# A change to a kernel

A Trainium2 kernel in raw Bass. Each change is traced through the code before it is run; then its result is given, and at the end why.

## The inputs

From the reference program:

~~~python
kernel_name = 'mk_hybrid_d1_jaxref_r4_6d0092'
~~~

The reference program's inputs, by name, type and shape:

~~~text
L0_attn_a_x: float32 [16, 512, 256]
L0_attn_a_Wq: float32 [256, 256]
L0_attn_a_Wk: float32 [256, 256]
L0_attn_a_Wv: float32 [256, 256]
L0_attn_a_Wo: float32 [256, 256]
L0_attn_b_Wq: float32 [8, 256, 32]
L0_attn_b_bq: float32 [8, 32]
L0_attn_b_Wk: float32 [8, 256, 32]
L0_attn_b_bk: float32 [8, 32]
L0_attn_b_Wv: float32 [8, 256, 32]
L0_attn_b_bv: float32 [8, 32]
L0_attn_b_Wc2q: float32 [8, 32, 8]
L0_attn_b_bc2q: float32 [8, 8]
L0_attn_b_Wo: float32 [256, 256]
L0_attn_b_bo: float32 [256]
L0_attn_b_g1: float32 [256]
L0_attn_b_beta1: float32 [256]
L0_attn_b_g2: float32 [256]
L0_attn_b_beta2: float32 [256]
L0_attn_b_W1: float32 [256, 1024]
L0_attn_b_b1: float32 [1024]
L0_attn_b_Wm: float32 [1024, 8]
L0_attn_b_bm: float32 [8]
L0_attn_b_Wqo: float32 [8, 1024]
L0_attn_b_bqo: float32 [1024]
L0_attn_b_W2: float32 [1024, 256]
L0_attn_b_b2: float32 [256]
L0_ffn_w_gate: float32 [704, 256]
L0_ffn_w_up: float32 [704, 256]
L0_ffn_w_down: float32 [256, 704]
~~~

## The kernel

This version passes the check below. Parts that the changes do not touch are left out, as marked.

~~~python
import concourse.bass as bass
from concourse import mybir
from contextlib import ExitStack
FP32 = mybir.dt.float32
FP16 = mybir.dt.float16
FP32R = mybir.dt.float32r
ALU = mybir.AluOpType
ACT = mybir.ActivationFunctionType
AX = mybir.AxisListType
P = 128
SEQS, SEQ, H = 16, 512, 256
TILES = SEQ // P
KC = H // P
# ... lines 14 to 16 left out
def wait(eng, sem, value):
    if not isinstance(value, int) or value > 0:
        eng.wait_ge(sem, value)
A_GROUPS = 16
A_AFTER_SWITCH = 12
A_STRIDE = 22
# ... lines 23 to 25 left out
A_NARROW = A_REST + P
A_WIDE = P + (TILES - 1) * A_NARROW
# ... lines 28 to 45 left out
def attention_a(nc, s_passed, xs, ident, consts, x_in, w_q, w_k, w_v, w_o, masks):
    front = len(A_SIDE_FRONT)
    ctx = ExitStack()
    with ctx:
        def sb(name, shape, dt=FP32):
            return ctx.enter_context(nc.sbuf_tensor("a_" + name, shape, dt))
        def pb(name, shape):
            return ctx.enter_context(nc.psum_tensor("a_" + name, shape, FP32))
        def sem(name):
            return ctx.enter_context(nc.semaphore("a_" + name))
# ... lines 56 to 81 left out
        turned = [pb(f"turned{j}", [P, TILES, P]) for j in range(2)]
# ... lines 83 to 103 left out
        s_inv = sem("inverse_sums_ready")
# ... lines 105 to 120 left out
        def part_pieces(job, row):
            if job != "K1":
                return [row[:, 0:SEQ]]
            blocks = row[:, P:A_WIDE].rearrange("p (t w) -> p t w", w=A_NARROW)
# ... lines 125 to 133 left out
        def mask_of(n):
# ... lines 135 to 137 left out
            at = SEQ + (P + (t - 1) * A_NARROW if t else 0)
# ... lines 139 to 160 left out
        def _(sp):
# ... lines 162 to 169 left out
            def place(s, job):
# ... lines 171 to 175 left out
                for b, h in enumerate(((0, 0, 1), (0, 1, 0))[i]):
                    for e in range(2):
                        frm = part[64 * e:64 * e + 64, i, h, 0:(A_WIDE if job == "K1" else SEQ)].bitcast(FP32)
                        at = slice(64 * e + 16 * b, 64 * e + 16 * b + 16)
# ... lines 180 to 184 left out
            def place_rest(s):
# ... lines 186 to 189 left out
                for t in range(TILES - 1):
                    rows = [r for r in range(A_STRIDE - 1, A_FAR * A_STRIDE, A_STRIDE) if r // P == t]
                    at = rows[0] // A_STRIDE
# ... lines 193 to 197 left out
            for dst, src in ((wq, w_q), (wk, w_k), (wv, w_v), (wo, w_o), (mask, masks)):
                sp.dma_start(dst[:], src).then_inc(s_w, 16)
# ... lines 200 to 227 left out
        def _(dve):
# ... lines 229 to 246 left out
            def move_side(s, order, job):
# ... lines 248 to 258 left out
                elif job[0] == "V":
# ... lines 260 to 262 left out
                    for e in range(2):
                        dst = vb[:, c, :, :, :].rearrange("p t j d -> p (t j) d")[:, :, 48 * e:48 * e + 16]
# ... lines 265 to 274 left out
            def mask_max(s, n, j):
# ... lines 276 to 278 left out
                else:
                    wait(dve, s_turn, (s - 1) * 64 + 4 * (n + 14) + j + 1 if not isinstance(s, int) or s else 0)
                dve.sem_inc(s_passed, 1)
                dve.tensor_tensor_reduce(out=probs[:, n % 2, j, 0:keys(n)], in0=mask_of(n), in1=score[j][:, 0:keys(n)],
                                         scale=-1.0, scalar=3.0e38, op0=ALU.add, op1=ALU.min,
                                         accum_out=negmax[:, n, j:j + 1]).then_inc(s_mask, 1)
            def move_turned(s, n, j):
# ... lines 286 to 289 left out
                dve.tensor_copy(pT[:, n % 2, j, 0:t, :], turned[0][:, 0:t, :]).then_inc(s_mv_v, 1)
            def reciprocals(s, c):
                dve.wait_ge(s_prob, s * 64 + 32 * c + 32)
                dve.reciprocal(out=inv_sums[:], in_=sums[:, c, :, :]).then_inc(s_inv, 1)
                dve.wait_ge(s_inv, 2 * s + c + 1)
                src = inv_sums[:].rearrange("p t h -> p (t h)").unsqueeze(2).to_broadcast([P, 8 * TILES, 16])
                dve.tensor_copy(rec[:, c, :, :].rearrange("p t (h d) -> p (t h) d", d=16), src).then_inc(s_rec, 1)
            def move_out(s, c):
                dve.wait_ge(s_rsb, s * 2 + c + 1)
                dve.wait_ge(s_pv, s * 16 + 8 * c + 8)
                dve.tensor_tensor(out=oT[:, c, :], in0=out_acc[:], in1=rsb[:], op=ALU.mult).then_inc(s_o, 1)
# ... lines 301 to 331 left out
        def _(act):
            def move_side(s, order, job):
# ... lines 334 to 336 left out
                if job == "xT0":
                    act.activation(xT[:, 0, :], side[:], ACT.Copy).then_inc(s_free, 1)
# ... lines 339 to 344 left out
                else:
                    s = sequence(s, job)
                    wait(act, s_o, s * 2 + c)
                    act.activation(rsb[:], side[:], ACT.Copy).then_inc(s_rsb, 1)
                    act.wait_ge(s_rsb, s * 2 + c + 1)
                    act.sem_inc(s_free, 1)
            def exps(s, n, j):
                act.wait_ge(s_mask, s * 64 + 4 * n + j + 1)
                c, t, e = group(n)
                if j == 0 and t == 0 and e == 0:
                    wait(act, s_rec, s * 2 + c - 1 if not isinstance(s, int) or s * 2 + c > 1 else 0)
# ... lines 356 to 358 left out
            def move_turned(s, n, j):
# ... lines 360 to 363 left out
                act.activation(pT[:, n % 2, j, 0:t, :], turned[1][:, 0:t, :], ACT.Copy).then_inc(s_mv_a, 1)
# ... lines 365 to 380 left out
        def _(pe):
            mm = nc.tensor.matmul
            def do_side(s, order, job):
# ... lines 384 to 405 left out
                else:
                    pe.wait_ge(s_o, of * 2 + 2)
                    for a in range(2):
                        t = 2 * c + a
                        for k2 in range(KC):
                            m = mm(side[:, a * H:(a + 1) * H], oT[:, k2, t * P:(t + 1) * P], wo[:, k2, :],
                                   start=k2 == 0, stop=k2 == KC - 1)
                m.then_inc(s_job, 1)
            def score_head(s, n, j):
                c, t, e = group(n)
                if n or not isinstance(s, int) or s:
# ... lines 417 to 420 left out
                if narrow(n):
                    at = P + (t - 1) * A_NARROW
                    m = mm(score[j][:, 0:A_NARROW], q, wide_k[0:112, j, at:at + A_NARROW], start=True, stop=True)
                else:
                    m = mm(score[j][:, 0:keys(n)], q, (wide_k if c else stack_k)[0:112, j, 0:keys(n)],
                           start=True, stop=True)
                m.then_inc(s_score, 1)
            def turn_head(s, n, j):
                pe.wait_ge(s_prob, s * 64 + 4 * n + j + 1)
                wait(pe, (s_mv_v, s_mv_a)[j % 2], s * 32 + 2 * n + j // 2)
                for u in range(chunks(n)):
                    rows = A_REST if narrow(n) and u else P
                    m = nc.tensor.transpose(turned[j % 2][0:rows, u, :], chunk(n, probs[:, n % 2, j, :], u), ident[:])
                m.then_inc(s_turn, 1)
            def weigh(s, n):
# ... lines 436 to 444 left out
                for u, value in enumerate(values):
                    for j in range(4):
                        m = mm(out_acc[32 * j:32 * j + 32, t * P:(t + 1) * P], value[:, j, 32 * e:32 * e + 32],
# ... lines 448 to 467 left out
B_HEADS, HD, NQ, FF = 8, 32, 8, 1024
FC = FF // P
CW_SCALE = 20.0 * 0.5 / 32.0 ** 0.5
BLOCK = 16
INNER = 704
XB = TILES * H // 16
IC = -(-INNER // P)
SIXTH = 1.0 / 6.0
SCALE_MIN = 1e-12
TIE_DOWN = 1.0 + 2.0 ** -22
GROW = 2.0 ** 22 * (1.0 - 2.0 ** -10)
FLOOR = 1.5 * 2.0 ** 22
def blocks(ap):
    return ap.rearrange("p (b k) -> p b k", k=BLOCK)
# ... lines 482 to 488 left out
def prepare(nc, ident, wguT, wdT, a, w, front):
    RP = 88
    RT = INNER // RP
    F = RT * H
    ctx = ExitStack()
    with ctx:
        def sb(name, shape, dt=FP32):
            return ctx.enter_context(nc.sbuf_tensor("w_" + name, shape, dt))
        def pb(name, shape):
            return ctx.enter_context(nc.psum_tensor("w_" + name, shape, FP32))
        def sem(name):
            return ctx.enter_context(nc.semaphore("w_" + name))
        items = [("gate", RP, F, a["w_gate"]), ("up", RP, F, a["w_up"]), ("down", P, KC * INNER, a["w_down"])]
# ... lines 502 to 504 left out
        amax = sb("amax", [P, 3, F // BLOCK])
        nscale = sb("nscale", [P, 3, F // BLOCK])
        inv = sb("inv", [P, 3, F // BLOCK])
# ... lines 508 to 523 left out
        bank = [pb(f"bank{i}", [P, SEQ]) for i in range(2)]
        fold = pb("fold", [P, KC, P])
        bias = pb("bias", [P, 16])
        up = pb("up", [P, KC, NQ])
        down = pb("down", [P, H])
        row2 = pb("row2", [P, H])
        row1 = pb("row1", [P, H])
# ... lines 531 to 534 left out
        s_inv = sem("inverse_ready")
        s_u = sem("normalised")
        s_mag = sem("magnitude_ready")
        s_mark = sem("marked")
        s_deq = sem("padding_zeroed_and_dequantised")
        s_turn = sem("turned")
# ... lines 541 to 549 left out
        for c in range(IC):
# ... lines 551 to 556 left out
        def shape(i):
            _, p, f, _ = items[i]
            return slice(0, p), f, f // BLOCK
        block = ctx.enter_context(nc.Block())
        @block.sync
        def _(sp):
            for (n, p, f, src), dst, s in zip(items, raw, s_raw):
                sp.dma_start(dst[:], src).then_inc(s, 16)
            for dst, name in head_loads:
                sp.dma_start(dst[:], a[name]).then_inc(s_heads, 16)
            for dst, name in loads:
                sp.dma_start(dst[:], a[name]).then_inc(s_w, 16)
        @block.gpsimd
        def _(pool):
            def divide(i):
                r, f, nb = shape(i)
                pool.wait_ge(s_inv, i + 1)
                pool.tensor_tensor(out=blocks(u[r, i % 2, 0:f]), in0=blocks(raw[i][:]), in1=spread(inv[r, i, 0:nb], nb),
                                   op=ALU.mult).then_inc(s_u, 1)
            def scale(i):
                r, f, nb = shape(i)
                pool.wait_ge(s_mark, 2 * i + 2)
                pool.tensor_tensor(out=blocks(raw[i][:]), in0=blocks(u[r, i % 2, 0:f]),
                                   in1=spread(nscale[r, i, 0:nb], nb), op=ALU.mult).then_inc(s_deq, 1)
            pool.memset(wdT[:, IC - 1, :], 0.0).then_inc(s_deq, 1)
# ... lines 582 to 584 left out
            scale(0)
            pool.wait_ge(s_deq, 2)
            divide(2)
            scale(1)
            scale(2)
# ... lines 590 to 592 left out
        def _(dve):
            def scales(i):
                r, f, nb = shape(i)
                dve.wait_ge(s_raw[i], 16)
                dve.tensor_reduce(out=amax[r, i, 0:nb], in_=blocks(raw[i][:]), axis=AX.X, op=ALU.max,
                                  apply_absolute_value=True).then_inc(s_v, 1)
                dve.wait_ge(s_v, 3 * i + 1)
                dve.tensor_scalar(out=nscale[r, i, 0:nb], in0=amax[r, i, 0:nb], scalar1=-SIXTH, scalar2=-SCALE_MIN,
                                  op0=ALU.mult, op1=ALU.min).then_inc(s_v, 1)
                dve.wait_ge(s_v, 3 * i + 2)
                dve.tensor_scalar(out=inv[r, i, 0:nb], in0=nscale[r, i, 0:nb], scalar1=-TIE_DOWN, scalar2=None,
                                  op0=ALU.mult).then_inc(s_v, 1)
                dve.wait_ge(s_v, 3 * i + 3)
                dve.reciprocal(out=inv[r, i, 0:nb], in_=inv[r, i, 0:nb]).then_inc(s_inv, 1)
            def mark(i):
                r, f, nb = shape(i)
                x, m = u[r, i % 2, 0:f], mag[r, 0:f]
                dve.wait_ge(s_mag, i + 1)
                dve.scalar_tensor_tensor(out=x, in0=m, scalar=FLOOR, in1=x, op0=ALU.max, op1=ALU.add).then_inc(s_mark, 1)
                dve.wait_ge(s_mark, 2 * i + 1)
                dve.scalar_tensor_tensor(out=x, in0=m, scalar=FLOOR, in1=x, op0=ALU.max,
                                         op1=ALU.subtract).then_inc(s_mark, 1)
            def move(n):
                m, k, half = turns[n]
                dve.wait_ge(s_turn, n + 1)
                if m < 2:
                    at = m * INNER + half * 4 * RP
                    dve.wait_ge(s_hi, n + 1)
                    dve.tensor_tensor(out=wguT[:, 1, k, at:at + 4 * RP], in0=bank[n % 2][:, 0:4 * RP],
                                      in1=wguT[:, 0, k, at:at + 4 * RP], op=ALU.subtract).then_inc(s_moved, 1)
                else:
                    q = min(P, INNER - k * P)
                    dve.tensor_copy(wdT[0:q, k, :], bank[n % 2][0:q, 0:H]).then_inc(s_moved, 1)
# ... lines 626 to 643 left out
            dve.tensor_scalar(out=w["wq"][:], in0=wq_in[:], scalar1=CW_SCALE, scalar2=None, op0=ALU.mult)
            dve.tensor_scalar(out=w["bq"][:], in0=bq_in[:], scalar1=CW_SCALE, scalar2=None, op0=ALU.mult)
# ... lines 646 to 648 left out
            dve.tensor_copy(w["wm"][:], up[:])
# ... lines 650 to 655 left out
        def _(act):
            def magnitude(i):
# ... lines 658 to 661 left out
                act.activation(mag[r, 0:f], u[r, i % 2, 0:f], ACT.Abs, scale=GROW).then_inc(s_mag, 1)
            def high(n):
                m, k, half = turns[n]
                act.wait_ge(s_turn, n + 1)
                at = m * INNER + half * 4 * RP
                act.activation(wguT[:, 0, k, at:at + 4 * RP], bank[n % 2][:, 0:4 * RP], ACT.Copy).then_inc(s_hi, 1)
# ... lines 668 to 677 left out
        def _(pe):
            mm = nc.tensor.matmul
            def turn(n):
# ... lines 681 to 683 left out
                if m < 2:
                    for e in range(4):
                        t = half * 4 + e
                        x = nc.tensor.transpose(bank[n % 2][:, e * RP:(e + 1) * RP],
                                                raw[m][:, t * H + k * P:t * H + (k + 1) * P], ident[0:RP, 0:RP])
                else:
                    q = min(P, INNER - k * P)
                    for e in range(KC):
                        x = nc.tensor.transpose(bank[n % 2][0:q, e * P:(e + 1) * P],
                                                raw[2][:, e * INNER + k * P:e * INNER + k * P + q], ident[:])
                x.then_inc(s_turn, 1)
            def fold_heads():
                for k in range(KC):
                    for i, m in enumerate((wqT, wkT)):
                        for n in range(KC):
                            mm(fold[:, k, i * 64:(i + 1) * 64], m[:, n, k * P:(k + 1) * P], c2q[:, n, :],
                               start=n == 0, stop=n == KC - 1)
                for i, b in enumerate((bq, bk)):
                    for n in range(KC):
                        mm(bias[64 * i:64 * i + 64, 0:1], c2q[:, n, :], b[:, n:n + 1], start=n == 0, stop=n == KC - 1)
                for n in range(KC):
                    mm(row1[:], bv[:, n:n + 1].to_broadcast([P, P]), w["wo"][:, n, :], start=n == 0, stop=n == KC - 1)
            def fold_up():
                for k in range(KC):
                    for n in range(FC):
                        mm(up[:, k, :], w1T[:, n, k * P:(k + 1) * P], wm[:, n, :], start=n == 0, stop=n == FC - 1)
            def fold_down():
                for n in range(FC):
                    mm(bias[:, 8:8 + NQ], b1[:, n:n + 1].to_broadcast([P, P]), wm[:, n, :], start=n == 0, stop=n == FC - 1)
                for n in range(FC):
                    mm(down[0:NQ, :], wqoT[:, n, :], w2[:, n, :], start=n == 0, stop=n == FC - 1)
                for n in range(FC):
                    m = mm(row2[:], bqo[:, n:n + 1].to_broadcast([P, P]), w2[:, n, :], start=n == 0, stop=n == FC - 1)
# ... lines 717 to 726 left out
class XFront:
    LN = 2 * TILES + 2
    def __init__(self, nc, tiles, ctx, tag, s_passed, consts, x_of, loads):
        def sb(name, shape, dt=FP32):
            return tiles.enter_context(nc.sbuf_tensor(f"{tag}_{name}", shape, dt))
        def sem(name):
            return ctx.enter_context(nc.semaphore(f"{tag}_{name}"))
# ... lines 734 to 761 left out
    def pool_norm(self, pool, s):
# ... lines 763 to 767 left out
        pool.tensor_tensor(out=self.shift[:], in0=self.nmean[:], in1=self.rstd[:], op=ALU.mult).then_inc(self.s_rstd, 1)
    def pool_divide(self, pool, s):
        pool.wait_ge(self.s_xinv, s + 1)
        pool.tensor_tensor(out=blocks(self.xu[:]), in0=blocks(self.xh[:]), in1=spread(self.x_inv[:], XB),
                           op=ALU.mult).then_inc(self.s_xu, 1)
    def pool_scale(self, pool, s):
        wait(pool, self.s_xT, 4 * s)
        pool.wait_ge(self.s_xnq, s + 1)
        pool.tensor_tensor(out=blocks(self.xq[:]), in0=blocks(self.x_mark[:]), in1=spread(self.x_nscale[:], XB),
                           op=ALU.mult).then_inc(self.s_xq, 1)
    def vector_norm(self, dve, s):
# ... lines 779 to 788 left out
        dve.tensor_scalar(out=self.nmean[:], in0=self.mv[:, :, 0], scalar1=-1.0, scalar2=None, op0=ALU.mult)
        dve.tensor_scalar(out=self.vare[:], in0=self.mv[:, :, 1], scalar1=LN_EPS, scalar2=None,
                          op0=ALU.add).then_inc(self.s_var, 1)
    def vector_scales(self, dve, s):
        wait(dve, self.s_xq, s)
        dve.wait_ge(self.s_xh, TILES * s + TILES)
        dve.tensor_reduce(out=self.x_amax[:], in_=blocks(self.xh[:]), axis=AX.X, op=ALU.max,
                          apply_absolute_value=True).then_inc(self.s_ln, 1)
        dve.wait_ge(self.s_ln, s * self.LN + 2 * TILES + 1)
        dve.tensor_scalar(out=self.x_nscale[:], in0=self.x_amax[:], scalar1=-SIXTH, scalar2=-SCALE_MIN,
                          op0=ALU.mult, op1=ALU.min)
        dve.tensor_scalar(out=self.x_amax[:], in0=self.x_amax[:], scalar1=SIXTH * TIE_DOWN, scalar2=SCALE_MIN,
                          op0=ALU.mult, op1=ALU.max).then_inc(self.s_ln, 1)
        dve.wait_ge(self.s_ln, s * self.LN + 2 * TILES + 2)
        dve.reciprocal(out=self.x_inv[:], in_=self.x_amax[:]).then_inc(self.s_xinv, 1)
    def vector_round(self, dve, s):
        dve.wait_ge(self.s_xu, s + 1)
        dve.wait_ge(self.s_xmag, s + 1)
        dve.scalar_tensor_tensor(out=self.x_mark[:], in0=self.x_mag[:], scalar=FLOOR, in1=self.xu[:],
                                 op0=ALU.max, op1=ALU.add).then_inc(self.s_xr, 1)
        dve.wait_ge(self.s_xr, s + 1)
        dve.scalar_tensor_tensor(out=self.x_mark[:], in0=self.x_mag[:], scalar=FLOOR, in1=self.x_mark[:],
                                 op0=ALU.max, op1=ALU.subtract).then_inc(self.s_xnq, 1)
    def scalar_standard(self, act, s):
        act.wait_ge(self.s_rstd, 2 * s + 2)
        wait(act, self.s_xu, s)
        for t in range(TILES):
            act.activation(self.xh[:, t * H:(t + 1) * H], self.x_of(s)[:, t, :], ACT.Identity,
                           bias=self.shift[:, t:t + 1], scale=self.rstd[:, t:t + 1]).then_inc(self.s_xh, 1)
    def scalar_magnitude(self, act, s):
        act.wait_ge(self.s_xu, s + 1)
# ... lines 820 to 826 stand in the diff
        def sb(name, shape, dt=FP32):
            return ctx.enter_context(nc.sbuf_tensor(f"{tag}_{name}", shape, dt))
        def pb(name, shape):
            return ctx.enter_context(nc.psum_tensor(f"{tag}_{name}", shape, FP32))
        def sem(name):
            return ctx.enter_context(nc.semaphore(f"{tag}_{name}"))
# ... lines 833 to 839 stand in the diff
        h_mag = sb("h_mag", [P, 2, INNER])
# ... lines 841 to 851 stand in the diff
        s_zero = sem("padding_zeroed")
        s_gate = sem("gate_ready")
        s_up = sem("up_ready")
        s_silu = sem("silu_ready")
        s_hid = sem("hidden_ready")
        s_h = sem("hidden_steps")
        s_hr = sem("hidden_marked")
        s_inv = sem("inverse_ready")
        s_hu = sem("hidden_normalised")
        s_mag = sem("magnitude_ready")
        s_nq = sem("hidden_rounded")
        s_hq = sem("hidden_quantised")
        s_hT = sem("hidden_turned")
        s_hTm = sem("hidden_turned_moved")
# ... lines 866 to 870 left out
        def has(q):
            return not isinstance(q, int) or q < SEQS
# ... lines 873 to 878 left out
        def slots(s):
            first = isinstance(s, int) and s == 0
            last = isinstance(s, int) and s == SEQS - 1
# ... lines 882 to 891 left out
        def _(sp):
# ... lines 893 to 902 left out
            for dst, src in kept:
                sp.dma_start(dst, src).then_inc(s_out, 16)
# ... lines 905 to 915 left out
        def _(pool):
            for i in range(2):
                m = pool.memset(hq[:, i, INNER:IC * P], 0.0)
            m.then_inc(s_zero, 1)
            def divide(s, t):
                T, i = tile(s, t), t % 2
                pool.wait_ge(s_inv, T + 1)
                pool.tensor_tensor(out=blocks(hu[:, i, :]), in0=blocks(hid[:, i, :]), in1=spread(inv[:, i, :], NB),
                                   op=ALU.mult).then_inc(s_hu, 1)
            def scale(s, t):
                T, i = tile(s, t), t % 2
                if not isinstance(T, int) or T >= 2:
                    pool.wait_ge(s_hT, T - 1)
                pool.wait_ge(s_nq, T + 1)
                pool.tensor_tensor(out=blocks(hq[:, i, 0:INNER]), in0=blocks(h_mark[:, i, :]),
                                   in1=spread(nscale[:, t, :], NB), op=ALU.mult).then_inc(s_hq, 1)
            def body(s):
                for n, t, behind in slots(s):
                    if n == 1 and has(s + 1):
                        front.pool_scale(pool, s + 1)
                    if behind(1):
                        scale(*behind(1))
                    if t is not None:
                        divide(s, t)
                    if n == 0 and has(s + 2):
                        front.pool_norm(pool, s + 2)
                    if n == 3 and has(s + 2):
                        front.pool_divide(pool, s + 2)
            front.pool_norm(pool, 1)
            front.pool_divide(pool, 1)
            run(pool, body)
        @block.vector
        def _(dve):
            def front_low(s, t):
                dve.wait_ge(s_xhi, 4 * s + t + 1)
                at = slice(t * P, (t + 1) * P)
                dve.tensor_tensor(out=xqT[:, 1, :, at], in0=xT_bank[:, 0:H].rearrange("p (k c) -> p k c", k=KC),
# ... lines 953 to 976 stand in the diff
                dve.wait_ge(s_mag, T + 1)
                if not isinstance(T, int) or T >= 2:
                    dve.wait_ge(s_hq, T - 1)
                dve.scalar_tensor_tensor(out=h_mark[:, i, :], in0=h_mag[:, i, :], scalar=FLOOR, in1=hu[:, i, :],
                                         op0=ALU.max, op1=ALU.add).then_inc(s_hr, 1)
                dve.wait_ge(s_hr, T + 1)
                dve.scalar_tensor_tensor(out=h_mark[:, i, :], in0=h_mag[:, i, :], scalar=FLOOR, in1=h_mark[:, i, :],
                                         op0=ALU.max, op1=ALU.subtract).then_inc(s_nq, 1)
            def residual(s, t):
                T = tile(s, t)
                dve.wait_ge(s_y, T + 1)
                dve.tensor_tensor(out=front.x_of(s)[:, t, :], in0=y_bank[:, 0:H], in1=front.x_of(s)[:, t, :],
                                  op=ALU.add).then_inc(s_add, 1)
            def body(s):
                for n, t, behind in slots(s):
                    if n < TILES and has(s + (n + 1) // TILES):
                        front_low(s + (n + 1) // TILES if n == 3 else s, (n + 1) % TILES)
                    if t is not None:
                        hidden(s, t)
                    if behind(3):
# ... lines 997 to 1000 left out
                        front.vector_round(dve, s + 1)
                    if n == 3 and has(s + 2):
                        front.vector_scales(dve, s + 2)
                    if behind(1):
                        round_hidden(*behind(1))
            front_low(0, 0)
            front.vector_norm(dve, 1)
            front.vector_scales(dve, 1)
            run(dve, body)
        @block.scalar
        def _(act):
            def front_move(s, t):
                act.wait_ge(front.s_xT, 4 * s + t + 1)
                act.activation(xqT[:, 0, :, t * P:(t + 1) * P], xT_bank[:, 0:H].rearrange("p (k c) -> p k c", k=KC),
                               ACT.Copy).then_inc(s_xhi, 1)
            def do_silu(s, t):
                T = tile(s, t)
# ... lines 1018 to 1025 stand in the diff
                    act.wait_ge(s_nq, T - 1)
                act.wait_ge(s_hu, T + 1)
                act.activation(h_mag[:, t % 2, :], hu[:, t % 2, :], ACT.Abs, scale=GROW).then_inc(s_mag, 1)
            def move_hidden(s, t):
                T = tile(s, t)
                if not isinstance(T, int) or T >= 2:
                    act.wait_ge(s_y, T - 1)
                act.wait_ge(s_hT, T + 1)
                act.activation(hqT[:, t % 2, :], hT_bank[:, 0:IC * P], ACT.Copy).then_inc(s_hTm, 1)
            def body(s):
                for n, t, behind in slots(s):
                    if n < TILES and has(s + (n + 1) // TILES):
                        front_move(s + (n + 1) // TILES if n == 3 else s, (n + 1) % TILES)
                    if t is not None:
                        do_silu(s, t)
                    if behind(3):
                        move_hidden(*behind(3))
                    if n == 0 and has(s + 1):
                        front.scalar_magnitude(act, s + 1)
                    if n == 2 and has(s + 2):
                        front.scalar_standard(act, s + 2)
                    if behind(1):
                        magnitude(*behind(1))
            front_move(0, 0)
            front.scalar_standard(act, 1)
            run(act, body)
        @block.tensor
        def _(pe):
            mm = nc.tensor.matmul
            def front_turn(s, t):
                pe.wait_ge(front.s_xq, s + 1)
                wait(pe, s_xTm, 4 * s + t)
                for k in range(KC):
# ... lines 1059 to 1078 stand in the diff
                wait(pe, s_hTm, T)
                for c in range(IC):
                    m = nc.tensor.transpose(hT_bank[:, c * P:(c + 1) * P], hq[:, t % 2, c * P:(c + 1) * P], ident[:])
                m.then_inc(s_hT, 1)
            def down(s, t):
                T = tile(s, t)
                wait(pe, s_add, T)
                pe.wait_ge(s_hTm, T + 1)
                for c in range(IC):
                    m = mm(y_bank[:, 0:H], hqT[:, t % 2, c * P:(c + 1) * P], wdT[:, c, :], start=c == 0, stop=c == IC - 1)
                m.then_inc(s_y, 1)
            def body(s):
                for n, t, behind in slots(s):
                    if t is not None:
                        expand(s, t, 0)
                    if behind(3):
# ... lines 1095 to 1100 stand in the diff
                        front_turn(s, n + 2)
                    if n in (2, 3) and has(s + 1):
                        front_turn(s + 1, n - 2)
            pe.wait_ge(s_zero, 1)
            front_turn(0, 0)
            front_turn(0, 1)
            run(pe, body)
B_GROUPS = 8
B_SLOTS = 16
PI_IN = 3.1415895
# ... lines 1111 to 1137 left out
B_BANK = {name: bank for _, _, name, bank, _ in B_JOBS}
def has(q):
    return not isinstance(q, int) or 0 <= q < SEQS
def b_jobs(s):
    return [(n, j, name) for n, j, name, _, off in B_JOBS if has(s + off)]
def b_count(s, bank, upto=None):
    of = [name for _, _, name in b_jobs(s) if bank in (None, B_BANK[name])]
    inside = 0 if upto is None else of.index(upto) + 1
    if isinstance(s, int):
        return sum(bank in (None, B_BANK[name]) for i in range(-2, s) for _, _, name in b_jobs(i)) + inside
    return s * len(of) + b_count(1, bank) - len(of) + inside
# ... lines 1149 to 1155 left out
def attention_b(nc, s_passed, ident, consts, w, u, kept, front, x_from, x_to):
    ctx = ExitStack()
    with ctx:
        def sb(name, shape, dt=FP32):
            return ctx.enter_context(nc.sbuf_tensor("b_" + name, shape, dt))
        def pb(name, shape):
            return ctx.enter_context(nc.psum_tensor("b_" + name, shape, FP32))
        def sem(name):
            return ctx.enter_context(nc.semaphore("b_" + name))
# ... lines 1165 to 1177 left out
        xT = sb("xT", [P, KC, SEQ])
        zT = sb("zT", [P, KC, SEQ])
        base = sb("base", [P, SEQ])
# ... lines 1181 to 1184 left out
        hi = sb("hi", [P, SEQ], FP16)
        lo = sb("lo", [P, SEQ], FP16)
        units = sb("units", [96, 2, B_HEADS, SEQ], FP16)
        part = sb("part", [P, 2, 2, SEQ], FP32R)
        stack = sb("stack", [P, 2, 2, 4, SEQ], FP32R)
# ... lines 1190 to 1196 left out
        oT = sb("oT", [P, 2, SEQ])
# ... lines 1198 to 1205 left out
        score = pb("score", [P, 4, SEQ])
        turned = [pb(f"turned{j}", [P, TILES, P]) for j in range(2)]
        out_acc = pb("out_acc", [P, SEQ])
        spare = pb("spare", [P, SEQ])
        bank = {"S": spare[:], "T0": turned[0][:].rearrange("p t c -> p (t c)"),
                "T1": turned[1][:].rearrange("p t c -> p (t c)")}
# ... lines 1212 to 1221 left out
        s_free = {b: sem(f"side_free_{b}") for b in bank}
# ... lines 1223 to 1240 left out
        s_inv = sem("inverse_sums_ready")
# ... lines 1242 to 1262 left out
        def _(sp):
# ... lines 1264 to 1283 left out
            def place(s, c):
# ... lines 1285 to 1287 left out
                for i, order in enumerate(((0, 0, 1), (0, 1, 0))):
                    for b, h in enumerate(order):
                        sp.dma_start(stack[32 * b:32 * b + 32, i, c, :, :].bitcast(FP32),
                                     part[:, i, h, :].bitcast(FP32)).then_inc(s_placed, 16)
            def body(s):
# ... lines 1293 to 1303 left out
                if s == SEQS - 1:
                    sp.wait_ge(s_turn, 32 * s + 16)
                    sp.sem_inc(s_passed, 1)
                    for dst, src in kept:
                        sp.dma_start(dst, src).then_inc(s_kept, 16)
# ... lines 1309 to 1316 left out
        def _(pool):
            tt = pool.tensor_tensor
            def rstd_of(q, k):
# ... lines 1320 to 1323 left out
                tt(out=shift[:, k, :], in0=nmean[:, k, :], in1=rstd[:, k, :], op=ALU.mult).then_inc(s_rstd[k], 1)
# ... lines 1325 to 1336 left out
            def affine1(q):
                pool.wait_ge(s_nrm1, 4 * q + 4)
                tt(out=x1[:], in0=x1[:], in1=row(G1), op=ALU.mult).then_inc(s_x1, 1)
# ... lines 1340 to 1345 left out
            def affine2(q):
                pool.wait_ge(s_nrm2, 4 * q + 4)
                tt(out=x2[:], in0=x2[:], in1=row(G2), op=ALU.mult).then_inc(s_x2, 1)
# ... lines 1349 to 1386 left out
        def _(dve):
            def steady(src, q, k):
# ... lines 1389 to 1396 left out
                dve.tensor_scalar(out=nmean[:, k, :], in0=mv[:, k, :, 0], scalar1=-1.0, scalar2=None, op0=ALU.mult)
# ... lines 1398 to 1410 left out
            def middle(s):
                q = s - 1
                freed(dve, s, "m0")
                dve.tensor_scalar(out=turns[:], in0=qm[:], scalar1=0.125, scalar2=0.25,
                                  op0=ALU.mult, op1=ALU.add).then_inc(s_m, 1)
# ... lines 1416 to 1423 left out
            def middle_product(q):
                dve.wait_ge(s_th, q + 1)
                dve.wait_ge(s_cos, q + 1)
                dve.tensor_tensor(out=qe[:], in0=th[:], in1=turns[:], op=ALU.mult).then_inc(s_qe, 1)
            def move_side(s, job):
                c = int(job[-1])
                q = s + B_OFFSET[job]
                side, done = bank[B_BANK[job]], s_free[B_BANK[job]]
                pair = side.rearrange("p (a h) -> p a h", a=2)
                d = slice(2 * c, 2 * c + 2)
# ... lines 1434 to 1443 left out
                elif job == "G0":
                    dve.tensor_tensor(out=base[:], in0=base[:], in1=side, op=ALU.mult).then_inc(done, 1)
# ... lines 1446 to 1463 left out
            def move_out(s, c):
                freed(dve, s, f"R{c}")
                dve.wait_ge(s_pv, s * 8 + 4 * c + 4)
                dve.tensor_tensor(out=oT[:, c, :], in0=out_acc[:], in1=rsb, op=ALU.mult).then_inc(s_o, 1)
# ... lines 1468 to 1472 left out
            def cosine_term(q, g, k):
                d = slice(2 * k, 2 * k + 2)
                dve.wait_ge(s_sin, 16 * q + 2 * g + k + 1)
                dve.scalar_tensor_tensor(out=u[:, g, d, :], in0=u[:, g, d, :], scalar=10.0, in1=score[:, d, :],
                                         op0=ALU.add, op1=ALU.mult).then_inc(s_u, 1)
            def total_max(s, n, j):
# ... lines 1479 to 1482 left out
                dve.tensor_tensor_reduce(out=u[:, n, j, :], in0=u[:, n, j, :], in1=score[:, j, :], scale=-0.05, scalar=3.0e38,
                                         op0=ALU.add, op1=ALU.min, accum_out=negmax[:, n, j:j + 1]).then_inc(s_mask, 1)
            def move_turned(s, n, j):
                dve.wait_ge(s_turn, 32 * s + 4 * n + j + 1)
                wait(dve, s_pv, 8 * s + n - 1)
                dve.tensor_copy(pT[:, n % 2, j, :, :], turned[0][:]).then_inc(s_mv_v, 1)
            def reciprocals(s, c):
                dve.wait_ge(s_prob, 32 * s + 16 * c + 16)
                dve.reciprocal(out=inv_sums[:], in_=sums[:, c, :, :]).then_inc(s_inv, 1)
                dve.wait_ge(s_inv, 2 * s + c + 1)
# ... lines 1493 to 1532 left out
        def _(act):
            def move_side(s, job):
# ... lines 1535 to 1541 left out
                if job == "G0":
                    freed(act, s, job)
                    wait(act, s_qs, 128 * q)
                    act.activation(hi[:], base[:], ACT.Copy).then_inc(s_uhi, 1)
                    return
                ready(act, s, job)
                if job[:2] == "xT":
                    act.activation(xT[:, c, :], side, ACT.Copy).then_inc(done, 1)
                elif job == "z0":
                    act.activation(zT[:, 0, :], side, ACT.Copy).then_inc(done, 1)
# ... lines 1552 to 1556 left out
                elif job[0] == "V":
                    act.activation(v[:, 2 * c:2 * c + 2, :], side.rearrange("p (a h) -> p a h", a=2),
                                   ACT.Copy).then_inc(done, 1)
                else:
                    wait(act, s_o, s * 2 + c)
                    act.activation(rsb, side, ACT.Copy).then_inc(done, 1)
# ... lines 1563 to 1565 left out
            def cosine_of(q):
                act.wait_ge(s_m, 4 * q + 4)
                act.activation(turns[:], turns[:], ACT.Sin, scale=TWO_PI_IN).then_inc(s_cos, 1)
            def standard(out, src, k, done):
                for t in range(TILES):
                    act.activation(out[:, t, :], src[:, t, :], ACT.Identity, bias=shift[:, k, t:t + 1],
                                   scale=rstd[:, k, t:t + 1]).then_inc(done, 1)
# ... lines 1573 to 1582 left out
            def sines(q, g, k):
# ... lines 1584 to 1587 left out
                act.activation(u[:, g, d, :], score[:, d, :], ACT.Sin, scale=PI_IN).then_inc(s_sin, 1)
# ... lines 1589 to 1595 left out
            def move_turned(s, n, j):
                act.wait_ge(s_turn, 32 * s + 4 * n + j + 1)
                wait(act, s_pv, 8 * s + n - 1)
                act.activation(pT[:, n % 2, j, :, :], turned[1][:], ACT.Copy).then_inc(s_mv_a, 1)
# ... lines 1600 to 1629 left out
        def _(pe):
            mm = nc.tensor.matmul
# ... lines 1632 to 1697 left out
            def dots(q, g, j):
# ... lines 1699 to 1706 left out
                mm(score[:, j, :], units[0:96, 0, h, t * P:(t + 1) * P], units[0:96, 1, h, :], start=True, stop=True).then_inc(s_dots, 1)
# ... lines 1708 to 1770 left out
def program(nc, a, out):
# ... lines 1772 to 1775 left out
    with ExitStack() as whole:
# ... lines 1777 to 1779 left out
        with nc.sbuf_tensor("b_u", [P, B_GROUPS, 4, SEQ], FP32) as u:
# ... lines 1781 to 1790 left out
        with ExitStack() as half:
            w = b_weights(lambda name, shape: half.enter_context(nc.sbuf_tensor("b_" + name, shape, FP32)))
            with ExitStack() as own:
                wguT = own.enter_context(nc.sbuf_tensor("f1_wguT", [P, 2, KC, 2 * INNER], FP32R))
# ... lines 1795 to 1877 left out
~~~

## The check

Each version is built for the chip and then run in the instruction-level simulator with its race detector on. The run must end, and the outputs must be finite and agree with the reference within bounds. A version can fail by a data race, a semaphore race, a deadlock, NaN or inf, wrong values, a read of memory that it has not written, or a refusal by the build. The simulator fills memory that was never written with NaN and refuses most reads of bytes that still belong to an earlier tile.

## Change 1, to the kernel above

~~~diff
--- before.py
+++ after.py
@@ -820,7 +820,6 @@
         act.activation(self.x_mag[:], self.xu[:], ACT.Abs, scale=GROW).then_inc(self.s_xmag, 1)
 def ffn(nc, tag, front, ident, wguT, wdT, x_from, x_to, kept):
     NB = INNER // BLOCK
-    HALF = INNER // 2
     LAG = 3
     ctx = ExitStack()
     with ctx:
@@ -833,7 +832,6 @@
         xqT = sb("xqT", [P, 2, KC, SEQ], FP32R)
         silu = sb("silu", [P, 2, INNER])
         hid = sb("hid", [P, 2, INNER])
-        amax = sb("amax", [P, 2, NB])
         nscale = sb("nscale", [P, TILES, NB])
         inv = sb("inv", [P, 2, NB])
         hu = sb("hu", [P, 2, INNER])
@@ -841,11 +839,12 @@
         h_mark = sb("h_mark", [P, 2, INNER])
         hq = sb("hq", [P, 2, IC * P])
         hqT = sb("hqT", [P, 2, IC * P])
-        gate = pb("gate", [P, 2, SEQ])
-        up = pb("up", [P, 2, SEQ])
+        gate_up = pb("gate_up", [P, 3 * SEQ])
         xT_bank = pb("xT_bank", [P, SEQ])
         hT_bank = pb("hT_bank", [P, 2 * SEQ])
+        scaled = pb("scaled", [P, SEQ])
         y_bank = pb("y_bank", [P, SEQ])
+        amax = [scaled[:, i * NB:(i + 1) * NB] for i in range(2)]
         s_out = sem("x_stored")
         s_xhi = sem("x_high_part_moved")
         s_xTm = sem("x_turned_moved")
@@ -953,24 +952,22 @@
                                   in1=xqT[:, 0, :, at], op=ALU.subtract).then_inc(s_xTm, 1)
             def hidden(s, t):
                 T, i = tile(s, t), t % 2
-                both = slice(0, HALF)
                 if not isinstance(T, int) or T >= 2:
                     dve.wait_ge(s_hu, T - 1)
                 dve.wait_ge(s_silu, T + 1)
                 dve.wait_ge(s_up, T + 1)
-                dve.tensor_tensor(out=hid[:, i, :].rearrange("p (a b) -> p a b", a=2),
-                                  in0=silu[:, i, :].rearrange("p (a b) -> p a b", a=2),
-                                  in1=up[:, :, both], op=ALU.mult).then_inc(s_hid, 1)
+                dve.tensor_tensor(out=hid[:, i, :], in0=silu[:, i, :], in1=gate_up[:, INNER:2 * INNER],
+                                  op=ALU.mult).then_inc(s_hid, 1)
                 dve.wait_ge(s_hid, T + 1)
-                dve.tensor_reduce(out=amax[:, i, :], in_=blocks(hid[:, i, :]), axis=AX.X, op=ALU.max,
+                dve.tensor_reduce(out=amax[i], in_=blocks(hid[:, i, :]), axis=AX.X, op=ALU.max,
                                   apply_absolute_value=True).then_inc(s_h, 1)
                 dve.wait_ge(s_h, 2 * T + 1)
-                dve.tensor_scalar(out=nscale[:, t, :], in0=amax[:, i, :], scalar1=-SIXTH, scalar2=-SCALE_MIN,
+                dve.tensor_scalar(out=nscale[:, t, :], in0=amax[i], scalar1=-SIXTH, scalar2=-SCALE_MIN,
                                   op0=ALU.mult, op1=ALU.min)
-                dve.tensor_scalar(out=amax[:, i, :], in0=amax[:, i, :], scalar1=SIXTH * TIE_DOWN, scalar2=SCALE_MIN,
+                dve.tensor_scalar(out=amax[i], in0=amax[i], scalar1=SIXTH * TIE_DOWN, scalar2=SCALE_MIN,
                                   op0=ALU.mult, op1=ALU.max).then_inc(s_h, 1)
                 dve.wait_ge(s_h, 2 * T + 2)
-                dve.reciprocal(out=inv[:, i, :], in_=amax[:, i, :]).then_inc(s_inv, 1)
+                dve.reciprocal(out=inv[:, i, :], in_=amax[i]).then_inc(s_inv, 1)
             def round_hidden(s, t):
                 T, i = tile(s, t), t % 2
                 dve.wait_ge(s_hu, T + 1)
@@ -1018,8 +1015,7 @@
                 if not isinstance(T, int) or T >= 2:
                     act.wait_ge(s_hid, T - 1)
                 act.wait_ge(s_gate, T + 1)
-                act.activation(silu[:, t % 2, :].rearrange("p (a b) -> p a b", a=2), gate[:, :, 0:HALF],
-                               ACT.Silu).then_inc(s_silu, 1)
+                act.activation(silu[:, t % 2, :], gate_up[:, 0:INNER], ACT.Silu).then_inc(s_silu, 1)
             def magnitude(s, t):
                 T = tile(s, t)
                 if not isinstance(T, int) or T >= 2:
@@ -1059,20 +1055,18 @@
                     m = nc.tensor.transpose(xT_bank[:, k * P:(k + 1) * P], front.xq[:, t * H + k * P:t * H + (k + 1) * P],
                                             ident[:])
                 m.then_inc(front.s_xT, 1)
-            def expand(s, t, which):
+            def expand(s, t, bank):
                 T = tile(s, t)
-                if which == 0:
+                if bank == 0:
                     pe.wait_ge(s_xTm, 4 * s + t + 1)
-                free = (s_silu, s_hid)[which]
-                wait(pe, free, T)
-                dst = (gate, up)[which]
-                for a in range(2):
-                    at = which * INNER + a * HALF
-                    products = [(k, i, j) for k in range(KC) for i, j in ((0, 0), (0, 1), (1, 0))]
-                    for p, (k, i, j) in enumerate(products):
-                        m = mm(dst[:, a, 0:HALF], xqT[:, i, k, t * P:(t + 1) * P], wguT[:, j, k, at:at + HALF],
-                               start=p == 0, stop=p == len(products) - 1)
-                m.then_inc((s_gate, s_up)[which], 1)
+                wait(pe, (s_silu, s_hid, s_hid)[bank], T)
+                at = slice(bank * SEQ, min((bank + 1) * SEQ, 2 * INNER))
+                products = [(k, i, j) for k in range(KC) for i, j in ((0, 0), (0, 1), (1, 0))]
+                for p, (k, i, j) in enumerate(products):
+                    m = mm(gate_up[:, at], xqT[:, i, k, t * P:(t + 1) * P], wguT[:, j, k, at],
+                           start=p == 0, stop=p == len(products) - 1)
+                if bank:
+                    m.then_inc((s_gate, s_up)[bank - 1], 1)
             def turn_hidden(s, t):
                 T = tile(s, t)
                 pe.wait_ge(s_hq, T + 1)
@@ -1095,6 +1089,7 @@
                         turn_hidden(*behind(3))
                     if t is not None:
                         expand(s, t, 1)
+                        expand(s, t, 2)
                     if behind(3):
                         down(*behind(3))
                     if n in (0, 1):
~~~

### Trace

1. Hunks in order.
- Constants: `HALF` (352) goes.
- SBUF: `amax`, [P, 2, 44] fp32, goes.
- PSUM: `gate` and `up`, two banks each, become `gate_up` [P, 1536]. `scaled` [P, 512] is added, and `amax` becomes two 44-column views of it.
- `hidden`: the product reads `gate_up[:, INNER:2 * INNER]`. The reduce, both `tensor_scalar` and the reciprocal use `amax[i]`.
- `do_silu`: reads `gate_up[:, 0:INNER]`.
- `expand`: its third argument is now a bank. It waits on `(s_silu, s_hid, s_hid)[bank]`. `s_gate` is raised by bank 1 and `s_up` by bank 2.
- PE body: `expand(s, t, 2)` is added after `expand(s, t, 1)`.

2. PSUM space. Before: 2 + 2 + `xT_bank` 1 + `hT_bank` 2 + `y_bank` 1 = 8 banks. After: `gate_up` 6144 bytes = 3, `xT_bank` 1, `hT_bank` 2, `scaled` 1, `y_bank` 1 = 8, which is exactly the 16 KiB per partition. Each size is a whole number of 2 KiB banks. Since the old set filled PSUM, the new one starts from the same empty space and each tensor begins on a bank boundary. SBUF shrinks by 352 bytes per partition.

3. Do the column ranges cover the product once? `at = slice(bank * SEQ, min((bank + 1) * SEQ, 2 * INNER))` gives 0:512, 512:1024 and 1024:1408. The same slice indexes `wguT[:, j, k, at]`, whose last dimension is 1408. In the old code `at = which * INNER + a * HALF` put gate weights at 0:704 and up weights at 704:1408. The readers take 0:704 and 704:1408. Values therefore match column for column, and no column is missing: 512 + 512 + 384 = 1408.

4. Matmul legality. Output widths are 512, 512 and 384 fp32, each within a single bank, and 512 is the allowed maximum. Each bank holds one accumulation group of six products, with `start=p == 0` on the first. The Trainium skill's PSUM page says a starting matmul clears written bits over its whole bank; bank 1 holds both gate and up columns, but they belong to a single group, so no partial sum is lost. `turn_hidden` falls between bank 0's group and bank 1's group, and writes `hT_bank` only.

5. Reads that cross banks. Silu reads 0:704, crossing at 512. The DVE product reads 704:1408, crossing at 1024. Is a contiguous crossing read legal? The Trainium skill's advanced details state that trn2 allows several PSUM banks to be read by one instruction. The product has one PSUM input (`gate_up`) and one SBUF input (`silu`). The shapes agree: [P, 704] three times.

6. `amax` operands. The reduce writes fp32 PSUM, a 4-byte dtype. `tensor_scalar` reads PSUM and writes SBUF `nscale`, then reads and writes PSUM in place. The reciprocal reads PSUM and writes SBUF `inv`. All run on VectorE. GpSimd's `divide` reads `inv` and `scale` reads `nscale`, both SBUF, so GpSimd never meets a PSUM operand. The views span 0:44 and 44:88, and `blocks(hid[:, i, :])` reduces to 44 values. The reduce writes every byte before the first read.

7. Order inside `amax`. Reduce, wait `s_h` ≥ 2T+1; two `tensor_scalar`, the second raising `s_h`; wait ≥ 2T+2; reciprocal. The two increments per tile still match. The second `tensor_scalar` overwrites what the first reads, with no wait between them; the kernel before the change has the same pair on its SBUF `amax` and passes the check. The first one's write goes elsewhere. Both halves share a bank, but only VectorE touches it, so no pair of engines can collide there.

8. Can silu(T) see unfinished bank 0? Bank 0's last matmul raises nothing; `s_gate` comes from bank 1's last matmul. The Trainium skill's TensorE page states matmuls start and complete in program order, so the later increment covers bank 0 and the transposes between. T = 0: no waits on free banks; banks 0 and 1 are written, `s_gate` = 1, silu waits for 1. Bank 2 follows, `s_up` = 1.

9. The shared bank 1 is the sharp place. Users: PE writes, ACT reads 512:704, DVE reads 704:1024.
- ACT against DVE, T = 0: `hidden` waits `s_silu` ≥ 1, so silu(0) has completed before the DVE read.
- PE for T = 1: bank 0 waits `s_silu` ≥ 1, while hidden(0) reads only banks 1 and 2. Bank 1 waits `s_hid` ≥ 1, so DVE is out; hidden(0) itself waited for silu(0), so ACT is out too. Bank 2 waits on the same value.
- ACT for T = 1: silu waits `s_gate` ≥ 2, raised after PE's `s_hid` ≥ 1 wait, so hidden(0) cannot overlap silu(1).
- PE writing bank 2 for T while silu(T) reads banks 0 and 1: disjoint banks.
A middle tile T = 20 repeats this with 20 and 21; the last, T = 63, waits for 63 and ends at 64.

10. Does delaying `s_gate` past `turn_hidden` and the `s_hid` wait close a cycle? In slot T, PE now runs expand 0, turn(T-3), expand 1, expand 2, down(T-3). Turn(T-3) needs `s_hq` ≥ T-2, raised by GpSimd's scale(T-3) in slot T-2, fed by round_hidden(T-3) on DVE and magnitude(T-3) on ACT in slot T-2. None needs silu(T). It also waits `s_hTm` ≥ T-3, move_hidden(T-4), ACT slot T-1. Expand 1 needs hidden(T-1), DVE slot T-1, whose silu(T-1) and `s_up` come from PE's slot T-1. Trip T = 3: turn(0) needs scale(0), slot 1; expand 1 needs `s_hid` ≥ 3, from hidden(2). No cycle.

11. Down(T-3) waits `s_hTm` ≥ T-2. ACT reaches move_hidden(T-3) after do_silu(T), which needs `s_gate` ≥ T+1; PE issued expand 1 before down, so that arrives. In slot n = 1, GpSimd's `pool_scale` waits for the turn of the fourth tile, at PE's slot end; everything PE does before it depends on earlier GpSimd slots only. In trailing slots `t` is None and all three expands are skipped together, so counts stay equal. The exact slot list is left out.

12. Leftover names: `HALF`, `gate` and `up` do not appear in the printed lines of `ffn`. The buffers `silu`, `hid` and `inv` keep their reuse waits.

13. Phase start: the positions of `xT_bank` and `hT_bank` shift by a bank. Every bank was already reused from the preceding phase; the lines that join phases are left out and are not guessed at.

14. Weighing. No operand, count, range or order was found broken. The riskiest new access is bank 1, shared by gate and up columns, closed by `wait(pe, (s_silu, s_hid, s_hid)[bank], T)` together with `dve.wait_ge(s_silu, T + 1)`. The forecast is a pass, with a small remainder for the unseen joins between phases.

Verdict before the run: it passes the check (chance of passing: 90 in 100).

### Result

The version passed the check. It also gave the right result on a Trainium2 chip.

## Why change 1 passed

A near version failed with a data race:

~~~text
PsumBankConflict: PSUM bank conflict (core 0): DVE WRITE(f1_scaled) and the earlier Activation WRITE(f1_scaled) both use PSUM bank 6, partitions 0-31, and nothing orders them: the earlier instruction is Activation instruction #1707 and engine DVE is only synchronized with Activation instructions through #1706.
Prior Instruction I-24265 : ACT Activation wait:S[f1_hidden_normalised]>=1 out=[dt.float32@f1_scaled_set:[[1024, 128], [1, 704]]] in=[dt.float32@f1_hu_set:[[1408, 128], [1, 704]], 0, 4190208, 0] func=ActivationFunctionType.Abs  update:S[f1_magnitude_ready]++1
[cut]
~~~

From that version to this one (the hunks that bear on the fault; 3 others are left out):

~~~diff
--- before.py
+++ after.py
@@ -836,14 +836,14 @@
         inv = sb("inv", [P, 2, NB])
         hu = sb("hu", [P, 2, INNER])
+        h_mag = sb("h_mag", [P, 2, INNER])
         h_mark = sb("h_mark", [P, 2, INNER])
         hq = sb("hq", [P, 2, IC * P])
         hqT = sb("hqT", [P, 2, IC * P])
         gate_up = pb("gate_up", [P, 3 * SEQ])
-        turned = pb("turned", [P, 2 * SEQ])
-        scaled = pb("scaled", [P, 2 * SEQ])
+        xT_bank = pb("xT_bank", [P, SEQ])
+        hT_bank = pb("hT_bank", [P, 2 * SEQ])
+        scaled = pb("scaled", [P, SEQ])
         y_bank = pb("y_bank", [P, SEQ])
-        hT_bank, xT_bank = turned[:, 0:IC * P], turned[:, IC * P:IC * P + H]
-        h_mag = scaled[:, 0:INNER]
-        amax = [scaled[:, INNER + i * NB:INNER + (i + 1) * NB] for i in range(2)]
+        amax = [scaled[:, i * NB:(i + 1) * NB] for i in range(2)]
         s_out = sem("x_stored")
         s_xhi = sem("x_high_part_moved")
@@ -975,8 +975,8 @@
                 if not isinstance(T, int) or T >= 2:
                     dve.wait_ge(s_hq, T - 1)
-                dve.scalar_tensor_tensor(out=h_mark[:, i, :], in0=h_mag, scalar=FLOOR, in1=hu[:, i, :],
+                dve.scalar_tensor_tensor(out=h_mark[:, i, :], in0=h_mag[:, i, :], scalar=FLOOR, in1=hu[:, i, :],
                                          op0=ALU.max, op1=ALU.add).then_inc(s_hr, 1)
                 dve.wait_ge(s_hr, T + 1)
-                dve.scalar_tensor_tensor(out=h_mark[:, i, :], in0=h_mag, scalar=FLOOR, in1=h_mark[:, i, :],
+                dve.scalar_tensor_tensor(out=h_mark[:, i, :], in0=h_mag[:, i, :], scalar=FLOOR, in1=h_mark[:, i, :],
                                          op0=ALU.max, op1=ALU.subtract).then_inc(s_nq, 1)
             def residual(s, t):
@@ -1019,7 +1019,8 @@
             def magnitude(s, t):
                 T = tile(s, t)
-                wait(act, s_nq, T)
+                if not isinstance(T, int) or T >= 2:
+                    act.wait_ge(s_nq, T - 1)
                 act.wait_ge(s_hu, T + 1)
-                act.activation(h_mag, hu[:, t % 2, :], ACT.Abs, scale=GROW).then_inc(s_mag, 1)
+                act.activation(h_mag[:, t % 2, :], hu[:, t % 2, :], ACT.Abs, scale=GROW).then_inc(s_mag, 1)
             def move_hidden(s, t):
                 T = tile(s, t)
~~~

`gate_up` puts gate columns 512:704 and up columns 704:1024 in one bank, which PE, ACT and DVE all use. `wait(pe, (s_silu, s_hid, s_hid)[bank], T)` holds PE back, `dve.wait_ge(s_silu, T + 1)` puts DVE after ACT, and `act.wait_ge(s_gate, T + 1)` puts ACT after PE.

The other new PSUM use is `amax` in `scaled`. It holds because every access to `scaled` is a VectorE one: `h_mag` stays in SBUF as `[P, 2, INNER]`.

The near version shows what that prevents. There `h_mag = scaled[:, 0:INNER]` covers columns 0:704 and `amax` starts at column 704, so both use the second bank of `scaled`, which by allocation order is the message's bank 6. The prior access is the ACT `Abs`, 704 wide, waiting for `f1_hidden_normalised` >= 1, so it is `magnitude` of tile 0. The DVE write is likely the `tensor_reduce` of `hidden` for tile 1. `body` calls `hidden(s, t)` before `round_hidden(*behind(1))`, whose `dve.wait_ge(s_mag, T + 1)` would have been the first wait on that ACT instruction.

The rule, from the message and the skill's PSUM page: two engines in one bank and quadrant must be ordered, even at disjoint columns.

The trace in hindsight. The forecast was right. Step 9 closed the shared bank 1, and step 7 closed the risk the near version shows, with "only VectorE touches it". Recounted: 512 + 512 + 384 = 1408; eight banks before and after; `s_h` rises by 2 per tile; 64 tiles.

Steps 9, 10 and 11 rested on `tile` and `slots`, whose bodies are left out. Step 13 rested on unseen lines between phases. The pass and the chip result settle these for this version, along with reads that cross a bank in step 5.

To carry over. When a scratch buffer moves from SBUF into PSUM, or two operands are packed across a bank edge, list every engine that touches each bank and find the semaphore wait ordering each pair, disjoint columns included.
